# A change to a kernel

A Trainium2 kernel in raw Bass. Each change is traced through the code before it is run; then its result is given, and at the end why.

## The inputs

The reference program's inputs, by name, type and shape:

~~~text
x: float32 [1250, 512]
src: int32 [41250]
dst: int32 [41250]
edge_attr_4: float32 [41250, 4]
edge_attr_8: float32 [41250, 8]
L0_gnn_W_up0: float32 [128, 128]
L0_gnn_W_up1: float32 [128, 128]
L0_gnn_W_mlp1: float32 [8, 64]
L0_gnn_W_mlp2: float32 [64, 64]
L0_gnn_W_mlp3: float32 [64, 64]
L0_gnn_W_mlp4: float32 [64, 512]
L0_gnn_W_out0: float32 [256, 128]
L0_gnn_W_out1: float32 [256, 128]
L0_mix_Wq: float32 [512, 512]
L0_mix_bq: float32 [512]
L0_mix_Wk: float32 [512, 512]
L0_mix_bk: float32 [512]
L0_mix_Wv: float32 [512, 512]
L0_mix_bv: float32 [512]
L0_mix_Wl: float32 [512, 512]
L0_mix_bl: float32 [512]
L0_ffn_ln_g: float32 [512]
L0_ffn_ln_b: float32 [512]
L0_ffn_w_r: float32 [8, 512]
L0_ffn_b_r: float32 [8]
L0_ffn_W1: float32 [8, 512, 2048]
L0_ffn_b1: float32 [8, 2048]
L0_ffn_W2: float32 [8, 2048, 512]
L0_ffn_b2: float32 [8, 512]
L1_gnn_W1: float32 [512, 1024]
L1_gnn_b1: float32 [1024]
L1_gnn_W2: float32 [1024, 512]
L1_gnn_b2: float32 [512]
L1_mix_w_qkv: float32 [512, 1536]
L1_mix_w_out: float32 [512, 512]
L1_mix_b_out: float32 [512]
L1_mix_ln_scale: float32 [512]
L1_ffn_router_w: float32 [11, 512]
L1_ffn_W1: float32 [6, 512, 341]
L1_ffn_b1: float32 [6, 341]
L1_ffn_W2: float32 [6, 341, 512]
L1_ffn_b2: float32 [6, 512]
~~~

## The kernel

This version passes the check below. Parts that the changes do not touch are left out, as marked.

~~~python
import math
from contextlib import ExitStack
import concourse.bass as bass
from concourse import mybir
P = 128
F32 = mybir.dt.float32
BF16 = mybir.dt.bfloat16
F16 = mybir.dt.float16
F32R = mybir.dt.float32r
I32 = mybir.dt.int32
ALU = mybir.AluOpType
ACT = mybir.ActivationFunctionType
AX_X = mybir.AxisListType.X
RMAX = bass.bass_isa.ReduceOp.max
SILU_2MOM = 1.679177
# ... lines 16 to 19 left out
        self.turn, self.used, self.at = 0, [0] * banks, {}
# ... lines 21 to 31 left out
def graph_block_kernel(nc, A, out):
    N, D = A["x"].shape
    E = A["src"].shape[0]
    NT = -(-N // P)
    NP = NT * P
    C = D // P
    MUL = A["L0_gnn_W_up0"].shape[0]
    HID = A["L0_gnn_W_mlp2"].shape[0]
    R = A["edge_attr_8"].shape[1]
    Y = A["edge_attr_4"].shape[1]
    J = 4
# ... lines 43 to 54 stand in the diff
    HALVES = 4
    EU = HALVES * 2 * P
    EDGE_UNITS = -(-(E + GRAIN) // EU)
    assert (E // GRAIN + 1) * GRAIN + EU <= EPAD
# ... lines 59 to 62 left out
    QUANTITIES = 10
# ... lines 64 to 68 left out
    with ctx:
        def sb(name, shape, dt=F32):
            return ctx.enter_context(nc.sbuf_tensor(name, shape, dt))
        def sem(name):
            return ctx.enter_context(nc.semaphore(name))
# ... lines 74 to 76 left out
        edge_in = dram("edge_in", (EPAD, R))
# ... lines 78 to 80 left out
        ident = sb("ident", [P, P])
# ... lines 82 to 104 left out
        big_a = sb("big_a", [P, NT * NP])
        with ExitStack() as overlay:
            shid_lo = overlay.enter_context(nc.sbuf_tensor("shid_lo", [P, 2, SC, TG], F32R))
        H1 = A["L1_gnn_b1"].shape[0]
        HC = H1 // P
        GW2_FIRST = 5
# ... lines 111 to 116 stand in the diff
        k_rows = big_b[:, 0:NT * D].rearrange("p (t d) -> p t d", d=D)
        v_rows = big_b[:, NT * D:2 * NT * D].rearrange("p (t d) -> p t d", d=D)
        msg_rows = big_b[:, 0:NT * QUANTITIES * MUL].rearrange("p (t d) -> p t d", d=QUANTITIES * MUL)
# ... lines 120 to 130 stand in the diff
            w2_lo = sb_r("w2_lo", [P, 2, D])
        with ExitStack() as overlay:
            overlay.enter_context(nc.sbuf_tensor("ahead_of_z", [P, NT * D], F32R))
            z_hi = overlay.enter_context(nc.sbuf_tensor("z_hi", [P, NT, D], F32R))
        with ExitStack() as overlay:
            z2_rest = overlay.enter_context(nc.sbuf_tensor("z2_rest", [P, HC, NP], F32R))
        wide = sb("wide", [P, 5 * C * D])
        def weight(region, i):
            return region[:, i * C * D:(i + 1) * C * D].rearrange("p (c d) -> p c d", d=D)
        spare_a, spare_b = big_a[:, 2 * NT * D:], big_b[:, 2 * NT * D:]
        w_rows = {"Wk": weight(wide, 0), "Wv": weight(wide, 1), "Wl": weight(wide, 2), "Wq": weight(big_a, 0)}
        w_T = {"Wk": weight(wide, 3), "Wv": weight(wide, 4), "Wl": weight(spare_a, 0)}
        m2, m3 = weight(wide, 0), weight(wide, 1)
        mix_bias = sb("mix_bias", [P, D])
        w_up = sb("w_up", [P, 2, MUL])
# ... lines 146 to 152 stand in the diff
        w_out = sb("w_out", [P, 2, 2, MUL])
        dst_int = sb("dst_int", [P, UNITS, J], I32)
        src_int = sb("src_int", [P, UNITS, J], I32)
        edge_y = spare_b[:, 0:UNITS * J * Y].rearrange("p (u k) -> p u k", u=UNITS)
        class Space:
            def __init__(self, region):
                self.region, self.used = region, 0
            def take(self, n):
                self.used += n
                assert self.used <= self.region.shape[-1]
                return self.region[:, self.used - n:self.used]
# ... lines 164 to 174 left out
        src_low = record_space.take(UNITS * J).bitcast(I32).rearrange("p (u j) -> p u j", j=J)
        src_f = record_space.take(UNITS * J).rearrange("p (u j) -> p u j", j=J)
        records = big_a[:, C * D:C * D + REC_UNITS * J * REC].rearrange("p (u j k) -> p u j k", j=J, k=REC)
        assert C * D + REC_UNITS * J * REC <= NT * D
        table_space = Space(table[:, NP // 2:])
        node_steps = table_space.take(NT * STEPS).rearrange("p (a n) -> p a n", a=NT)
# ... lines 181 to 190 stand in the diff
        record = [edge_space2.take(2 * REC).rearrange("p (j k) -> p j k", j=2) for q in range(HALVES)]
        hot = [edge_space2.take(2 * GRAIN).rearrange("p (j n) -> p j n", j=2) for q in range(HALVES)]
        hot_y = [edge_space2.take(2 * Y * GRAIN).rearrange("p (j y n) -> p j y n", j=2, y=Y) for q in range(HALVES)]
        hot_low = [edge_space2.take(P).bitcast(BF16).rearrange("p (j n) -> p j n", j=2) for q in range(HALVES)]
        hot_step = [edge_space2.take(NT * STEPS).bitcast(BF16).rearrange("p (j a n) -> p j a n", j=2, a=NT) for q in range(HALVES)]
        block_steps = [edge_space2.take(NT * STEPS).rearrange("p (a n) -> p a n", a=NT) for k in range(2)]
        msg_stage = [edge_space2.take(3 * MUL) for k in range(2)]
        adj_stage = [edge_space2.take(NT * STEPS).rearrange("p (a n) -> p a n", a=NT) for k in range(2)]
        edge_space2.take(max(0, mlp_space.used - edge_space2.used))
        first_record = [edge_space2.take(2 * REC).rearrange("p (j k) -> p j k", j=2) for q in range(2)]
        edge_space3 = Space(big_b)
        prod = [edge_space3.take(2 * 8 * MUL).rearrange("p (j c u) -> p j c u", j=2, c=8) for q in range(HALVES)]
# ... lines 203 to 208 stand in the diff
        ring = BankRing(8)
        ring.plan([("wT", w, c) for w in ("Wk", "Wv", "Wl") for c in range(C)])
# ... lines 211 to 235 left out
        loads = {}
# ... lines 237 to 244 left out
        padding_ready = sem("padding_ready")
# ... lines 246 to 250 left out
        sender_stored = sem("sender_stored")
# ... lines 252 to 263 stand in the diff
        w4_ready = sem("w4_ready")
        hi_ready = sem("hi_ready")
        record_loaded = [sem(f"record_loaded{q}") for q in range(HALVES)]
        records_ready = sem("records_ready")
        records_stored = sem("records_stored")
        gathered = [sem(f"gathered{q}") for q in range(HALVES)]
# ... lines 270 to 456 left out
        for g, turn in enumerate(TURN_TILES):
# ... lines 458 to 543 left out
        def _(sp):
            sp.wait_ge(padding_ready, 1)
# ... lines 546 to 558 left out
            sp.dma_start(edge_in[0:E, :].rearrange("(a b) r -> a (b r)", a=split),
                         A["edge_attr_8"].rearrange("(a b) r -> a (b r)", a=split)).then_inc(loads["edge_in"], 16)
            sp.wait_ge(padding_ready, 2)
            zero_row = zeros16[0:1, :].bitcast(F32)
            for e0 in range(E, EPAD, D // 2 // R):
                n = min(D // 2 // R, EPAD - e0)
# ... lines 565 to 573 stand in the diff
                sp.dma_start(w_mlp3[half, half], A["L0_gnn_W_mlp3"]).then_inc(loads["mlp"], 16)
                sp.dma_start(w_mlp4[half, :], A["L0_gnn_W_mlp4"]).then_inc(loads["mlp"], 16)
            for k in range(2):
                sp.dma_start(w_out[:, k, :, :], A[f"L0_gnn_W_out{k}"].rearrange("(c p) v -> p c v", p=P))\
                    .then_inc(loads["mlp"], 16)
# ... lines 579 to 590 left out
                             zeros16[:, :].bitcast(F32).unsqueeze(1).to_broadcast([P, TILES - sure, D // 2])).then_inc(tokens_zeroed, 16)
            sp.wait_ge(records_ready, 1)
# ... lines 593 to 598 stand in the diff
            sp.wait_ge(records_stored, 16)
            sp.wait_ge(products_done, 8)
            first = sp.value_load(span[0:1, 0, 0:1], min_val=0, max_val=XPAD - P)
# ... lines 602 to 617 stand in the diff
                sp.dma_start(h3_slot[q][:, :, :].bitcast(F32),
                             edge_hidden[:, q % 2, :, :, x].rearrange("h t c x -> (t c) h x"))\
                    .then_inc(half_loaded[q], 16)
            def record_load(q, s, x):
                sp.wait_ge(gathered[q], s * 32)
                sp.sem_inc(loop_entered, 1)
                sp.wait_ge(hot_y_ready, s * 4 + q + 1)
                sp.wait_ge(hot_low_ready, s * 4 + q + 1)
                sp.wait_ge(step_ready, s * 4 + q + 1)
# ... lines 627 to 634 stand in the diff
                first = sp.value_load(span[0:1, 0, bass.ds(b, 1)], min_val=0, max_val=XPAD - P)
                sp.reg_mov(at, first)
                with sp.Fori(0, block_units(sp, b)) as u:
                    s = next_step(sp, step)
                    for c in range(2):
                        x0 = sp.snap(at, min_val=0, max_val=XPAD - P)
                        for q in (2 * c, 2 * c + 1):
                            hidden_load(q, s, bass.ds(x0, P))
                            record_load(q, s, bass.ds(x0, P))
                        sp.reg_add(at, at, P)
            s = next_step(sp, step)
            for q in range(2):
                hidden_load(q, s, slice(0, P))
                record_load(q, s, slice(0, P))
            sp.wait_ge(padding_ready, 4)
            sp.wait_ge(msg_flushed, NB + 2)
            for t in range(NT):
                last_block = min((t * P + P - 1) // BLOCK, NB - 1)
                for k in range(2):
                    sp.wait_ge(msg_stored[k], 64 * (1 + (last_block + 2 - k) // 2))
# ... lines 655 to 658 left out
            def spread(dst, name, what):
                sp.dma_start(dst, A[name].rearrange("(a d) -> a d", a=1).to_broadcast([P, A[name].shape[0]]))\
                    .then_inc(loads[what], 16)
            filled(sp, ("routersT",))
            sp.dma_start(expert_b2[:, :], A["L0_ffn_b2"]).then_inc(loads["expert_b2"], 16)
            sp.wait_ge(padding_ready, 5)
            sp.dma_start(bias_rows[0:HC, :], A["L1_gnn_b1"].rearrange("(c f) -> c f", f=P)).then_inc(loads["biases"], 16)
            flat_b1 = A["L1_ffn_b1"].rearrange("e f -> (e f)")
            sp.dma_start(bias_rows[HC:HC + SC - 1, :], flat_b1[0:(SC - 1) * P].rearrange("(c f) -> c f", f=P))\
                .then_inc(loads["biases"], 16)
            sp.dma_start(bias_rows[HC + SC - 1:HC + SC, 0:hidden_rows(SC - 1)],
                         flat_b1[(SC - 1) * P:SE * SF].rearrange("(c f) -> c f", c=1)).then_inc(loads["biases"], 16)
            def expert_weights(a, e, part):
                if part in (1, "1 first", "1 last"):
                    src = A["L0_ffn_W1"][bass.ds(e, 1), :, :] if not isinstance(e, int) else A["L0_ffn_W1"][e:e + 1, :, :]
                    src = src.rearrange("e (c p) f -> p (e c) f", p=P)
                    if part != "1 last":
                        sp.dma_start(ew1[a][:, 0:C // 2, :], src[:, 0:C // 2, :]).then_inc(ew1_loaded[a], 16)
                    if part != "1 first":
                        sp.dma_start(ew1[a][:, C // 2:, :], src[:, C // 2:, :]).then_inc(ew1_loaded[a], 16)
                else:
                    src = A["L0_ffn_W2"][bass.ds(e, 1), :, :] if not isinstance(e, int) else A["L0_ffn_W2"][e:e + 1, :, :]
                    src = src.rearrange("e (c p) d -> p (e c) d", p=P)
                    if part != "hi":
                        sp.dma_start(ew2_lo[a], src[:, 0:HALF, :]).then_inc(ew2_loaded[a], 16)
                    if part != "lo":
                        sp.dma_start(ew2_hi[a], src[:, HALF:FC, :]).then_inc(ew2_loaded[a], 16)
# ... lines 686 to 712 left out
            sp.dma_start(grid(big_b, a0, GW2_FIRST, D), gw2_rows[:, 0:GW2_FIRST, :]).then_inc(loads["gw1"], 16)
# ... lines 714 to 720 left out
            sp.dma_start(grid(big_b, 0, HC - GW2_FIRST, D), gw2_rows[:, GW2_FIRST:, :]).then_inc(loads["gw2_last"], 16)
# ... lines 722 to 733 left out
            sp.dma_start(grid(big_b, SHID_END, SC - 1 - SW2_FIRST, D), full_chunks[:, SW2_FIRST:, :]).then_inc(loads["sw2"], 16)
# ... lines 735 to 741 left out
            sp.wait_ge(out_stored, 16 * NT)
        @block.gpsimd
# ... lines 744 to 750 stand in the diff
            nc.gpsimd.iota(iota_nodes[:, :], [[1, NP]], base=0, channel_multiplier=0,
                           allow_small_or_imprecise_dtypes=True)
# ... lines 753 to 772 left out
            for tab, a, w in ((dst_int[:, :, :], A["dst"], 1), (src_int[:, :, :], A["src"], 1),
# ... lines 774 to 776 left out
                if q:
                    pool.dma_start(tab[0:q, FULL, :], a[FULL * U * w:(FULL * U + q * J) * w]
                                   .rearrange("(p k) -> p k", k=J * w)).then_inc(loads["edge_tables"], 16)
# ... lines 780 to 786 left out
            if rest:
                pool.dma_start(dst_groups[E // per_row:E // per_row + 1, 0:rest], A["dst"][E - rest:E].rearrange("(p k) -> p k", p=1))\
# ... lines 789 to 792 left out
            nc.gpsimd.tensor_copy(ident16[:, :], ident[:, :]).then_inc(consts_ready, 1)
# ... lines 794 to 808 stand in the diff
            def gather(q, indices):
                for j in range(2):
                    nc.gpsimd.indirect_dma_start(
                        out=sent[q][:, j, :], out_offset=None, in_=sender_table,
                        in_offset=bass.IndirectOffsetOnAxis(ap=indices[j], axis=0),
# ... lines 814 to 819 left out
            pool.sem_inc(hot_y_ready, 8)
# ... lines 821 to 824 left out
            with pool.Fori(0, NB) as b:
                with pool.Fori(0, block_units(pool, b)) as u:
                    s = next_step(pool, step)
                    for q in range(HALVES):
# ... lines 829 to 831 left out
                        pool.sem_inc(loop_entered, 1)
# ... lines 833 to 835 left out
                        pool.wait_ge(record_loaded[ahead], s * 16 + (q + 2) // HALVES * 16)
                        pool.wait_ge(products_done, s * 4 + q + 3)
                        pool.sem_inc(loop_entered, 1)
                        gather(ahead, record_senders(ahead))
            nc.gpsimd.memset(bias_rows, 0.0).then_inc(padding_ready, 1)
# ... lines 841 to 870 left out
            def tiles(start, end):
                with pool.Fori(start, end) as t:
                    pool.wait_ge(tile_transposed, t + 2)
                    pool.sem_inc(loop_entered, 1)
                    pool.dma_start(tile_rows, tokens_sorted[bass.ds(t * P + 2 * P, P), :]).then_inc(tile_loaded, 16)
                    pool.wait_ge(tile_out_ready, t + 2)
                    pool.sem_inc(loop_entered, 1)
                    pool.dma_start(mixed_sorted[bass.ds(t * P, P), :], tile_out).then_inc(tile_stored, 16)
                    pool.wait_ge(tile_stored, t * 16 + 16)
                    pool.sem_inc(tile_out_free, 1)
# ... lines 881 to 892 left out
        def _(act):
            def deviations(n, dst=rstd):
                act.wait_ge(stats_ready, n + 1)
                nc.scalar.activation(dst[:, :], meanvar[:, :, 1], ACT.Sqrt).then_inc(std_ready, 1)
# ... lines 897 to 905 left out
            for t in range(NT):
                full, free = filled(act, ("sender", t))
                nc.scalar.activation(sender_rows[:, t, :], full, ACT.Copy, scale=MUL ** -0.5).then_inc(free, 1)
# ... lines 909 to 912 left out
            nc.scalar.activation(kv_T[HD:P, :, HD:P], full[HD:P, :, HD:P], ACT.Copy, scale=N ** -0.5).then_inc(free, 1)
# ... lines 914 to 927 left out
            def spread(dst, name, what):
                act.dma_start(dst, A[name].rearrange("(a d) -> a d", a=1).to_broadcast([P, A[name].shape[0]]))\
# ... lines 930 to 950 stand in the diff
            for k in range(2):
                act.sem_inc(msg_stored[k], 64)
# ... lines 953 to 958 left out
            def block_steps_of(b, k):
                act.wait_ge(block_steps_ready, b + 1)
                act.sem_inc(loop_entered, 1)
# ... lines 962 to 970 left out
            def block_flush(i, k, s):
                act.wait_ge(scatter_done, s * 4 + HALVES + 4)
# ... lines 973 to 977 left out
            def block_store(b, k):
                act.wait_ge(msg_flushed, b + 3)
                act.sem_inc(loop_entered, 1)
                at = 0
                for g, n in enumerate((3, 2, 2, 3)):
                    act.dma_start(msg_dram[bass.ds(b * BLOCK, BLOCK), at * MUL:(at + n) * MUL],
                                  msg_stage[k][g * GRAIN:g * GRAIN + BLOCK, 0:n * MUL]).then_inc(msg_stored[k], 16)
# ... lines 985 to 1008 left out
            act.sem_inc(loop_entered, 1)
# ... lines 1010 to 1015 left out
            def messages(t):
# ... lines 1017 to 1019 left out
                nc.scalar.activation(msg_T[:, t % 2, 0:D], full, ACT.Copy, scale=alpha).then_inc(free, 1)
# ... lines 1021 to 1054 left out
            def tile_T_half(n):
                act.wait_ge(tile_transposed, n)
                for c in range(C // 2, C):
                    last = nc.scalar.activation(tile_T[:, c, :], tile_psum(c), ACT.Identity,
                                                scale=ln_g[:, c, :], bias=ln_b[:, c, :])
                last.then_inc(tile_T_half_ready, 1)
            act.wait_ge(tiles_ready, 1)
            act.sem_inc(gelu_done, UP_BANKS)
# ... lines 1063 to 1083 left out
            for t in range(NT + 1):
                if t < NT:
                    root(t)
                if t:
                    act.wait_ge(ln_ready[3], t)
                    nc.scalar.activation(z_hi[:, t - 1, :], xn2_rows[:, t - 1, :], ACT.Copy, scale=dinv[:, t - 1:t]).then_inc(z_ready, 1)
# ... lines 1090 to 1094 left out
            def sums(t):
# ... lines 1096 to 1098 left out
                nc.scalar.activation(ah_rows[:, t % 2, :], full, ACT.Copy, scale=dinv[:, t:t + 1]).then_inc(free, 1)
# ... lines 1100 to 1112 left out
            for t in range(NT):
                full, _ = filled(act, ("y2", t))
                nc.scalar.activation(z2_hi[:, t, :], full, ACT.Copy, scale=dinv[:, t:t + 1]).then_inc(z_ready, 1)
# ... lines 1116 to 1136 left out
            for c in range(C):
                full, free = filled(act, ("m5", c))
                nc.scalar.activation(m5[:, c, :], full, ACT.Copy, scale=k_scale[:, c:c + 1]).then_inc(free, 1)
# ... lines 1140 to 1156 left out
            def sw2_leading(g, j):
# ... lines 1158 to 1164 left out
                nc.scalar.activation(w2_hi[0:r, j % 2, :], sw2[j][0:r, :], ACT.Copy, scale=hidden_w[0:r, j:j + 1]).then_inc(sw2_hi_ready, 1)
# ... lines 1166 to 1185 left out
        def _(dve):
            steps = [0]
            def settle(ins):
                steps[0] += 1
                ins.then_inc(dve_step, 1)
                dve.wait_ge(dve_step, steps[0])
            def layer_norm(src, dst, n):
# ... lines 1193 to 1205 left out
                for t in range(NT):
                    nc.vector.tensor_scalar(dst[:, t, :], src[:, t, :], meanvar[:, t, 0:1], rstd[:, t:t + 1],
                                            ALU.subtract, ALU.mult).then_inc(ln_ready[n], 1)
# ... lines 1209 to 1257 left out
            nc.vector.tensor_tensor(drawn[:, :, :, Y + 1], src_f, drawn[:, :, :, Y], ALU.subtract).then_inc(records_ready, 1)
            dve.wait_ge(loads["mix_b"], 64)
            for t in range(NT):
                for w, b, dst in (("Wk", "bk", k_rows), ("Wv", "bv", v_rows)):
                    full, free = filled(dve, (w, t))
                    nc.vector.tensor_tensor(dst[:, t, :], full, b_row[b][:, :], ALU.add).then_inc(free, 1)
            full, free = filled(dve, ("mix_bias",))
            nc.vector.tensor_tensor(mix_bias[:, :], full, b_row["bl"][:, :], ALU.add).then_inc(free, 1)
            drained(dve, ("mix_bias",))
            for t in range(NT):
# ... lines 1268 to 1303 stand in the diff
            dve.sem_inc(adj_turned, 2)
# ... lines 1305 to 1400 left out
            for t in range(NT + 1):
                if t >= 4:
                    add_router_bias(t - 4)
                if t < NT:
# ... lines 1405 to 1407 left out
                    nc.vector.tensor_tensor(v, full[:, MUL:].rearrange("p (m u) -> p m u", m=3), v, ALU.add).then_inc(free, 1)
                    drained(dve, ("conv", t))
                    numbers[t] = moments(x_rows[:, t, :], t, True)
                if t:
                    inverse_roots(t - 1, numbers[t - 1], 2)
                    nc.vector.tensor_scalar(hx_rows[:, t - 1, :], x_rows[:, t - 1, :], meanvar[:, t - 1, 0:1], ln_root[:, t - 1, 1:2],
                                            ALU.subtract, ALU.mult).then_inc(ln_ready[2], 1)
# ... lines 1415 to 1425 left out
            nc.vector.tensor_tensor(gap[:, :], top_val[:, :, 1], top_val[:, :, 0], ALU.subtract).then_inc(gap_ready, 1)
# ... lines 1427 to 1476 left out
            def hidden_rest(t, f):
                dve.wait_ge(gelu_done, t * FC + f + UP_BANKS + 1)
                nc.vector.tensor_tensor(hid_lo[:, f % HID_SLOTS, :], hid[:, f % HID_SLOTS, :], hid_hi[:, f % HID_SLOTS, :].bitcast(F32),
                                        ALU.subtract).then_inc(hid_split, 1)
            def w2_rest(t, a, f):
                w2 = w2_chunk(a, f)
                dve.wait_ge(w2_hi_ready, t * FC + f + 1)
                nc.vector.tensor_tensor(w2_lo[:, f % 2, :], w2, w2_hi[:, f % 2, :].bitcast(F32), ALU.subtract).then_inc(w2_split, 1)
# ... lines 1485 to 1492 left out
            def z_rest(t):
                dve.wait_ge(z_ready, t + 1)
                nc.vector.scalar_tensor_tensor(z_lo[:, t, :], xn2_rows[:, t, :], dinv[:, t:t + 1], z_hi[:, t, :].bitcast(F32),
                                               ALU.mult, ALU.subtract).then_inc(z_split, 1)
            dve.sem_inc(tile_out_ready, 1)
            tile_transposed_out(1)
            dve.sem_inc(tile_out_free, 1)
            with dve.Fori(0, EX // 2) as i:
                bounds = expert_bounds(dve, i)
                for a in range(2):
                    with dve.Fori(bounds[a], bounds[a + 1]) as t:
# ... lines 1504 to 1512 left out
                        nc.vector.tensor_copy(tile_out, psum[:, Y_BANK, :]).then_inc(tile_out_ready, 1)
            for t in range(NT + 1):
# ... lines 1515 to 1518 left out
                if t:
                    u = t - 1
                    inverse_roots(u, numbers[u])
                    nc.vector.tensor_scalar(xn2_rows[:, u, :], x_rows[:, u, :], meanvar[:, u, 0:1], ln_root[:, u, 0:1],
                                            ALU.subtract, ALU.mult).then_inc(ln_ready[3], 1)
# ... lines 1524 to 1526 left out
            for t in range(NT):
                full, free = filled(dve, ("y2", t))
                dve.wait_ge(z_ready, NT + t + 1)
                nc.vector.scalar_tensor_tensor(z2_lo(t), full.rearrange("p (c n) -> p c n", c=C), dinv[:, t:t + 1],
                                               z2_hi[:, t, :].bitcast(F32).rearrange("p (c n) -> p c n", c=C),
                                               ALU.mult, ALU.subtract).then_inc(free, 1)
# ... lines 1533 to 1548 left out
            def queries(t):
                full, free = filled(dve, ("q", t))
                settle(nc.vector.tensor_reduce(q_max[:, :], heads(full), AX_X, ALU.max))
                nc.vector.tensor_tensor(heads(q_rows[:, t, :]), heads(full), q_max[:, :].unsqueeze(2).to_broadcast([P, HEADS, HD]),
                                        ALU.subtract).then_inc(free, 1)
# ... lines 1554 to 1596 left out
            def routing():
                full, free = filled(dve, ("route",))
                settle(nc.vector.tensor_reduce(route_f[:, 0:1], full[0:1, 0:PARTS], AX_X, ALU.max))
                nc.vector.tensor_scalar(route[:, :], full[0:1, 0:PARTS], route_f[:, 0:1], None, ALU.subtract).then_inc(free, 1)
# ... lines 1601 to 1635 left out
            def sw2_rest(g, j):
                r = hidden_rows(j)
                dve.wait_ge(sw2_hi_ready, g * SC + j + 1)
                nc.vector.scalar_tensor_tensor(w2_lo[0:r, j % 2, :], sw2[j][0:r, :], hidden_w[0:r, j:j + 1],
                                               w2_hi[0:r, j % 2, :].bitcast(F32), ALU.mult, ALU.subtract).then_inc(sw2_split, 1)
            for key in ffn_order():
# ... lines 1642 to 1650 left out
                elif key[0] == "up":
# ... lines 1652 to 1654 left out
                    nc.vector.tensor_tensor(shid_lo[0:r, g % 2, j, 0:n], shid_full[0:r, j % SHID_SLOTS, 0:n],
                                            shid_hi[0:r, g % 2, j, 0:n].bitcast(F32), ALU.subtract).then_inc(shid_split, 1)
# ... lines 1657 to 1667 left out
        def _(pe):
# ... lines 1669 to 1704 left out
            for c in range(C):
                for t in range(NT):
                    r = slice(0, rows(t))
                    last = nc.tensor.matmul(out_b[:, c * P:c * P + P], v_rows[r, t, c * P:c * P + P],
# ... lines 1709 to 1716 stand in the diff
            for c in range(C):
                drained(pe, ("m2", c))
# ... lines 1719 to 1732 left out
            for t in range(NT):
                out_b, full = claim(pe, ("mix", t))
                for c in range(C):
                    last = nc.tensor.matmul(out_b, xn_T[:, c, tile_cols[t]], m3[:, c, :], start=(c == 0), stop=(c == C - 1))
# ... lines 1737 to 1765 stand in the diff
                    last = nc.tensor.matmul(tile_w[q % 2][:, j, :], h3_slot[q][:, j, :], w4_lo[:, :], start=False, stop=True)
                last.then_inc(weights_done, 1)
            pe.sem_inc(weights_done, 8)
            pe.sem_inc(scatter_done, 8)
            pe.wait_ge(padding_ready, 2)
# ... lines 1771 to 1777 left out
            def block_work(b, k):
# ... lines 1779 to 1783 left out
                with pe.Fori(0, units) as u:
                    s = next_step(pe, step)
                    for q in range(HALVES):
                        ahead = (q + 2) % HALVES
                        pe.wait_ge(products_done, s * 4 + q + 5)
                        pe.wait_ge(half_loaded[ahead], s * 16 + (q + 2) // HALVES * 16)
# ... lines 1790 to 1903 left out
            pe.sem_inc(chunk_used, HID_SLOTS)
            with pe.Fori(0, EX // 2) as i:
                bounds = expert_bounds(pe, i)
                for a in range(2):
                    lo, hi = bounds[a:a + 2]
                    pe.wait_ge(ew1_loaded[a], i * 32 + 32)
                    pe.sem_inc(loop_entered, 1)
# ... lines 1911 to 2115 left out
~~~

## The check

Each version is built for the chip and then run in the instruction-level simulator with its race detector on. The run must end, and the outputs must be finite and agree with the reference within bounds. A version can fail by a data race, a semaphore race, a deadlock, NaN or inf, wrong values, a read of memory that it has not written, or a refusal by the build. The simulator fills memory that was never written with NaN and refuses most reads of bytes that still belong to an earlier tile.

## Change 1, to the kernel above

~~~diff
--- before.py
+++ after.py
@@ -43,12 +43,13 @@
     U = J * P
     UNITS = -(-E // U)
     FULL = E // U
-    PAIRS = 3
-    TURNS = -(-UNITS // (2 * PAIRS))
-    EPAD = TURNS * 2 * PAIRS * U
+    RING = 3
+    TURN_UNITS = 4
+    TURNS = -(-UNITS // TURN_UNITS)
+    EPAD = TURNS * TURN_UNITS * U
     XPAD = EPAD // J
     REC = 8
-    REC_UNITS = TURNS * 2 * PAIRS
+    REC_UNITS = TURNS * TURN_UNITS
     GRAIN, BLOCK = 32, 28
     NB = -(-N // BLOCK)
     assert NB % 2 == 1 and (NB - 1) * BLOCK + GRAIN <= NP
@@ -111,6 +112,8 @@
         with ExitStack() as overlay:
             overlay.enter_context(nc.sbuf_tensor("ahead_of_z2", [P, (HC - GW2_FIRST) * D], F32R))
             z2_hi = overlay.enter_context(nc.sbuf_tensor("z2_hi", [P, NT, D], F32R))
+        with ExitStack() as overlay:
+            h3_parts = overlay.enter_context(nc.sbuf_tensor("h3_parts", [P, RING, 2, 2, TURN_UNITS * P], F32R))
         big_b = sb("big_b", [P, NT * NP])
         ln_rows = big_a[:, 0:NT * D].rearrange("p (t d) -> p t d", d=D)
         sender_rows = big_a[:, NT * D:2 * NT * D].rearrange("p (t d) -> p t d", d=D)
@@ -120,11 +123,12 @@
         with ExitStack() as overlay:
             def sb_r(name, shape):
                 return overlay.enter_context(nc.sbuf_tensor(name, shape, F32R))
-            h3_parts = [sb_r(f"h3_parts{a}", [P, 2, 2, 2 * P]) for a in range(PAIRS)]
+            H3_OUT = RING * 2 * TURN_UNITS * P
+            sb_r("ahead_of_slots", [P, H3_OUT])
             h3_slot = [sb_r(f"h3_slot{q}", [P, 2, P]) for q in range(HALVES)]
             w4_hi = sb_r("w4_hi", [P, 4 * MUL])
             w4_lo = sb_r("w4_lo", [P, 4 * MUL])
-            OVERLAY = 2 * PAIRS * 4 * P + HALVES * 2 * P + 2 * 4 * MUL
+            OVERLAY = H3_OUT + HALVES * 2 * P + 2 * 4 * MUL
             W2_HI = A["L0_ffn_W1"].shape[2] // P // 2 * D
             sb_r("ahead_of_w2", [P, 2 * W2_HI - OVERLAY])
             w2_hi = sb_r("w2_hi", [P, 2, D])
@@ -146,7 +150,6 @@
         bq_col = sb("bq_col", [P, C])
         b_row = {n: sb(f"{n}_row", [P, D]) for n in ("bk", "bv", "bl")}
         kv_T = sb("kv_T", [P, C, P])
-        w_mlp1 = sb("w_mlp1", [J * R, 2, 2 * HID])
         w_mlp2 = sb("w_mlp2", [P, P])
         w_mlp3 = sb("w_mlp3", [P, P])
         w_mlp4 = sb("w_mlp4", [P, 4 * MUL])
@@ -181,10 +184,12 @@
         block_base = table_space.take(NB)
         span = table_space.take(2 * NB)[0:1, :].bitcast(I32).rearrange("p (k b) -> p k b", k=2)
         mlp_space = Space(wide[:, OVERLAY:])
-        ea_slot = [mlp_space.take(2 * J * R).rearrange("p (h k) -> p h k", h=2) for a in range(PAIRS)]
-        ea_T = [mlp_space.take(2 * P)[0:J * R, :] for a in range(PAIRS)]
-        h_slot = [mlp_space.take(4 * P) for a in range(PAIRS)]
-        h3_out = [mlp_space.take(4 * P) for a in range(PAIRS)]
+        ea_slot = [mlp_space.take(TURN_UNITS * J * R).rearrange("p (u k) -> p u k", u=TURN_UNITS) for a in range(RING)]
+        ea_T = [mlp_space.take(P) for a in range(RING)]
+        w_mlp1 = mlp_space.take(2 * 2 * 2 * HID).rearrange("p (w q m) -> p w q m", w=2, q=2)
+        mlp_space2 = Space(big_b[:, RING * 4 * TURN_UNITS * P:(NT - 1) * QUANTITIES * MUL])
+        h_slot = [mlp_space2.take(2 * TURN_UNITS * P).rearrange("p (k x) -> p k x", k=2) for a in range(RING)]
+        h3_out = [wide[:, a * 2 * TURN_UNITS * P:(a + 1) * 2 * TURN_UNITS * P].rearrange("p (q x) -> p q x", q=2) for a in range(RING)]
         edge_space = Space(xn_T[:, :, :].rearrange("p c n -> p (c n)")[:, 2 * D:])
         sent = [edge_space.take(2 * D).rearrange("p (j d) -> p j d", j=2) for q in range(HALVES)]
         edge_space2 = Space(wide[:, OVERLAY:])
@@ -203,6 +208,11 @@
         msg_T = wide[:, 0:4 * D].rearrange("p (k n) -> p k n", k=2)
         assert edge_space.used <= C * NP - 2 * D and max(mlp_space.used, edge_space2.used) <= 5 * C * D - OVERLAY
         psum = ctx.enter_context(nc.psum_tensor("psum", [P, 8, 512], F32))
+        halves = [slice(0, HID), slice(HID, 2 * HID)]
+        def layer_banks(n):
+            return psum[:, n % RING * 2:n % RING * 2 + 2, :]
+        def ea_bank(n):
+            return psum[:, 6 + n % 2, 0:P]
         msg_psum = [psum[:, k, 0:3 * MUL] for k in range(2)]
         adj_psum = [psum[:, 2 + k, 0:NT * STEPS] for k in range(2)]
         tile_w = [psum[:, 4 + 2 * q:6 + 2 * q, :] for q in range(2)]
@@ -252,12 +262,12 @@
         reach_ready = sem("reach_ready")
         reach_max_ready = sem("reach_max_ready")
         span_ready = sem("span_ready")
-        ea_loaded = [sem(f"ea_loaded{a}") for a in range(PAIRS)]
-        ea_transposed = [sem(f"ea_transposed{a}") for a in range(PAIRS)]
+        ea_loaded = [sem(f"ea_loaded{a}") for a in range(RING)]
+        ea_transposed = sem("ea_transposed")
         ea_T_ready = sem("ea_T_ready")
-        layer_done = [sem(f"layer_done{a}") for a in range(PAIRS)]
-        silu_done = [sem(f"silu_done{a}") for a in range(PAIRS)]
-        h3_stored = [sem(f"h3_stored{a}") for a in range(PAIRS)]
+        layer_done = [sem(f"layer_done{k}") for k in range(3)]
+        silu_done = [sem(f"silu_done{k}") for k in range(3)]
+        h3_stored = [sem(f"h3_stored{a}") for a in range(RING)]
         first_records_loaded = sem("first_records_loaded")
         h3_split = sem("h3_split")
         half_loaded = [sem(f"half_loaded{q}") for q in range(HALVES)]
@@ -565,9 +575,6 @@
                 sp.dma_start(edge_in[e0:e0 + n, :].rearrange("(a b) r -> a (b r)", a=1), zero_row[:, 0:n * R])\
                     .then_inc(loads["edge_in"], 16)
             sp.wait_ge(padding_ready, 3)
-            for j in range(J):
-                sp.dma_start(w_mlp1[R * j:R * j + R, j // 2, HID * (j % 2):HID * (j % 2) + HID], A["L0_gnn_W_mlp1"])\
-                    .then_inc(loads["mlp"], 16)
             for j in range(2):
                 half = slice(HID * j, HID * j + HID)
                 sp.dma_start(w_mlp2[half, half], A["L0_gnn_W_mlp2"]).then_inc(loads["mlp"], 16)
@@ -593,6 +600,12 @@
             record_rows = edge_records.rearrange("(x j) k -> x (j k)", j=J)
             sp.dma_start(record_rows.rearrange("(u p) k -> p u k", p=P),
                          records.rearrange("p u j k -> p u (j k)")).then_inc(records_stored, 16)
+            sp.wait_ge(padding_ready, 4)
+            for u in range(TURN_UNITS):
+                for j in range(J):
+                    row = (u * J + j) * R
+                    sp.dma_start(w_mlp1[row:row + R, u % 2, j // 2, HID * (j % 2):HID * (j % 2) + HID], A["L0_gnn_W_mlp1"])\
+                        .then_inc(loads["mlp"], 16)
             def record_cols(q):
                 return slice(q % 2 * 2 * REC, (q % 2 + 1) * 2 * REC)
             sp.wait_ge(span_ready, 1)
@@ -602,16 +615,14 @@
             for q in range(2):
                 sp.dma_start(first_record[q].rearrange("p j k -> p (j k)"),
                              record_rows[bass.ds(first, P), record_cols(q)]).then_inc(first_records_loaded, 16)
-            for a in range(PAIRS):
-                sp.sem_inc(h3_stored[a], 32)
             hidden_cols = edge_hidden.rearrange("h q t c x -> h c (q t) x")
-            with sp.Fori(0, TURNS) as i:
-                for a in range(PAIRS):
-                    sp.wait_ge(h3_split, i * PAIRS + a + 4)
-                    for h in range(2):
-                        sp.dma_start(hidden_cols[h, :, :, bass.ds(i * (2 * PAIRS * P) + 2 * a * P, 2 * P)],
-                                     h3_parts[a][h * HID:(h + 1) * HID, :, :, :].rearrange("p q t x -> p (q t) x").bitcast(F32))\
-                            .then_inc(h3_stored[a], 16)
+            for n in range(TURNS):
+                a = n % RING
+                sp.wait_ge(h3_split, n + 1)
+                for h in range(2):
+                    sp.dma_start(hidden_cols[h, :, :, n * TURN_UNITS * P:(n + 1) * TURN_UNITS * P],
+                                 h3_parts[h * HID:(h + 1) * HID, a, :, :, :].rearrange("p q t x -> p (q t) x").bitcast(F32))\
+                        .then_inc(h3_stored[a], 16)
             def hidden_load(q, s, x):
                 sp.wait_ge(weights_done, s * 4 + q + 1)
                 sp.sem_inc(loop_entered, 1)
@@ -627,8 +638,8 @@
                 sp.sem_inc(loop_entered, 1)
                 sp.dma_start(record[q].rearrange("p j k -> p (j k)"),
                              record_rows[x, record_cols(q)]).then_inc(record_loaded[q], 16)
-            for a in range(PAIRS):
-                sp.wait_ge(h3_stored[a], 32 + TURNS * 32)
+            for a in range(RING):
+                sp.wait_ge(h3_stored[a], len(range(a, TURNS, RING)) * 32)
             step = step_counter(sp, "sp_step")
             at = sp.alloc_register("sp_at")
             with sp.Fori(0, NB) as b:
@@ -744,7 +755,6 @@
         def _(pool):
             nc.gpsimd.memset(x_rows[:, NT - 1, :], 0.0).then_inc(padding_ready, 1)
             nc.gpsimd.memset(zeros16[:, :], 0.0).then_inc(padding_ready, 1)
-            nc.gpsimd.memset(w_mlp1[:, :, :], 0.0)
             nc.gpsimd.memset(w_mlp2[:, :], 0.0)
             nc.gpsimd.memset(w_mlp3[:, :], 0.0).then_inc(padding_ready, 1)
             nc.gpsimd.memset(ident[:, :], 0.0).then_inc(ident_zeroed, 1)
@@ -794,15 +804,16 @@
             pool.wait_ge(reach_ready, 1)
             nc.gpsimd.partition_all_reduce(reach_all, reach, P, RMAX).then_inc(reach_max_ready, 1)
             pool.wait_ge(loads["edge_in"], 16 * (1 + PAD_DMAS))
-            with pool.Fori(0, TURNS) as i:
-                for a in range(PAIRS):
-                    pool.wait_ge(ea_transposed[a], i + 1)
-                    pool.dma_start(ea_slot[a][:, :, :], edge_in.rearrange("(u p j) r -> u p (j r)", p=P, j=J)
-                                 [bass.ds(i * (2 * PAIRS) + 2 * a, 2), :, :].rearrange("u p k -> p u k"))\
-                        .then_inc(ea_loaded[a], 16)
+            pool.wait_ge(ea_transposed, RING)
+            nc.gpsimd.memset(w_mlp1, 0.0).then_inc(padding_ready, 1)
+            for n in range(TURNS):
+                pool.wait_ge(ea_transposed, max(RING, n + 1))
+                pool.dma_start(ea_slot[n % RING][:, :, :], edge_in.rearrange("(u p j) r -> u p (j r)", p=P, j=J)
+                               [n * TURN_UNITS:(n + 1) * TURN_UNITS, :, :].rearrange("u p k -> p u k"))\
+                    .then_inc(ea_loaded[n % RING], 16)
             pool.wait_ge(records_ready, 1)
             nc.gpsimd.memset(msg_rows[P - GRAIN:P, NT - 1, :], 0.0).then_inc(padding_ready, 1)
-            pool.wait_ge(padding_ready, 4)
+            pool.wait_ge(padding_ready, 5)
             pool.wait_ge(sender_stored, 16)
             pool.wait_ge(span_ready, 1)
             pool.wait_ge(products_done, 8)
@@ -930,21 +941,23 @@
                     .then_inc(loads[what], 16)
             spread(router_bias[:, :], "L0_ffn_b_r", "router_bias")
             spread(b_row["bl"][:, :], "L1_gnn_b2", "router_bias")
-            for a in range(PAIRS):
-                act.sem_inc(silu_done[a], 3)
-            with act.Fori(0, TURNS) as i:
-                for layer in range(3):
-                    for a in range(PAIRS):
-                        act.wait_ge(layer_done[a], i * 3 + layer + 4)
-                        dst = h_slot[a][:, :]
-                        src = psum[:, 2 * a + 1, :]
-                        if layer == 2:
-                            act.wait_ge(h3_split, i * PAIRS + a + 1)
-                            dst = h3_out[a]
-                        scale = R ** -0.5 if layer == 0 else SILU_2MOM * HID ** -0.5
-                        nc.scalar.activation(dst, src, ACT.Silu, scale=scale).then_inc(silu_done[a], 1)
+            def silu(layer, n):
+                if not 0 <= n < TURNS:
+                    return
+                act.wait_ge(layer_done[layer], n + 1)
+                dst = h_slot[n % RING]
+                if layer == 2:
+                    dst = h3_out[n % RING]
+                    if n >= RING:
+                        act.wait_ge(h3_split, n - RING + 1)
+                scale = R ** -0.5 if layer == 0 else SILU_2MOM * HID ** -0.5
+                nc.scalar.activation(dst, layer_banks(n), ACT.Silu, scale=scale).then_inc(silu_done[layer], 1)
+            for n in range(TURNS + 2):
+                silu(2, n - 2)
+                silu(1, n - 1)
+                silu(0, n)
             act.wait_ge(span_ready, 1)
-            act.wait_ge(h3_split, PAIRS * (1 + TURNS))
+            act.wait_ge(h3_split, TURNS)
             act.sem_inc(step_ready, 8)
             act.sem_inc(msg_flushed, 2)
             act.sem_inc(adj_flushed, 2)
@@ -1268,36 +1281,34 @@
                 settle(nc.vector.tensor_tensor(x_rows[:, t, :], x_rows[:, t, :], mix_bias[:, :], ALU.add))
                 full, free = filled(dve, ("mix", t))
                 nc.vector.tensor_tensor(x_rows[:, t, :], full, x_rows[:, t, :], ALU.add).then_inc(free, 1)
-            dve.wait_ge(loads["mlp"], 16 * (J + 8))
+            dve.wait_ge(loads["mlp"], 16 * (TURN_UNITS * J + 8))
             settle(nc.vector.tensor_copy(w4_hi[:, :], w_mlp4[:, :]))
             nc.vector.tensor_tensor(w4_lo[:, :], w_mlp4[:, :], w4_hi[:, :].bitcast(F32), ALU.subtract).then_inc(w4_ready, 1)
-            def edge_inputs(a, turn, layers):
-                dve.wait_ge(ea_transposed[a], turn + 2)
-                dve.wait_ge(layer_done[a], layers)
-                nc.vector.tensor_copy(ea_T[a][:, :], psum[0:J * R, 2 * a, 0:2 * P]).then_inc(ea_T_ready, 1)
-            def split_hidden(a, turn, layers):
-                dve.wait_ge(silu_done[a], layers)
-                dve.wait_ge(h3_stored[a], turn * 32 + 32)
-                out_pair = h3_out[a].rearrange("p (q x) -> p q x", q=2)
-                settle_turn(nc.vector.tensor_copy(h3_parts[a][:, :, 0, :], out_pair), a, turn)
-                nc.vector.tensor_tensor(h3_parts[a][:, :, 1, :], out_pair, h3_parts[a][:, :, 0, :].bitcast(F32), ALU.subtract)\
+            def edge_inputs(n):
+                dve.wait_ge(ea_transposed, RING + n + 1)
+                if n >= RING:
+                    dve.wait_ge(layer_done[0], n - RING + 1)
+                nc.vector.tensor_copy(ea_T[n % RING], ea_bank(n)).then_inc(ea_T_ready, 1)
+            def split_hidden(n):
+                a = n % RING
+                dve.wait_ge(silu_done[2], n + 1)
+                if n >= RING:
+                    dve.wait_ge(h3_stored[a], n // RING * 32)
+                nc.vector.tensor_copy(h3_parts[:, a, :, 0, :], h3_out[a]).then_inc(hi_ready, 1)
+                dve.wait_ge(hi_ready, n + 1)
+                nc.vector.tensor_tensor(h3_parts[:, a, :, 1, :], h3_out[a], h3_parts[:, a, :, 0, :].bitcast(F32), ALU.subtract)\
                     .then_inc(h3_split, 1)
-            def settle_turn(ins, a, turn):
-                ins.then_inc(hi_ready, 1)
-                dve.wait_ge(hi_ready, turn * PAIRS + a + 1)
             dve.sem_inc(hot_low_ready, 8)
             dve.sem_inc(products_done, 8)
-            for a in range(PAIRS):
-                dve.sem_inc(h3_split, 1)
-                edge_inputs(a, 0, 1)
-            with dve.Fori(0, TURNS - 1) as i:
-                for a in range(PAIRS):
-                    edge_inputs(a, i + 1, i * 3 + 4)
-                for a in range(PAIRS):
-                    split_hidden(a, i, i * 3 + 6)
-            for a in range(PAIRS):
-                split_hidden(a, TURNS - 1, (TURNS - 1) * 3 + 6)
-            dve.wait_ge(h3_split, PAIRS * (1 + TURNS))
+            edge_inputs(0)
+            for n in range(TURNS):
+                if n + 1 < TURNS:
+                    edge_inputs(n + 1)
+                if n >= 2:
+                    split_hidden(n - 2)
+            for n in range(TURNS - 2, TURNS):
+                split_hidden(n)
+            dve.wait_ge(h3_split, TURNS)
             dve.wait_ge(records_stored, 16)
             nc.vector.memset(adj_stage[1], 0.0)
             settle(nc.vector.memset(adj_T[:, :, N // BLOCK * BLOCK:], 0.0))
@@ -1709,8 +1720,7 @@
                                             k_rows[r, t, c * P:c * P + P], start=(t == 0), stop=(t == NT - 1))
             last.then_inc(full, 1)
             drained(pe, ("kvT",))
-            for a in range(PAIRS):
-                pe.sem_inc(ea_transposed[a], 1)
+            pe.sem_inc(ea_transposed, RING)
             for c in range(C):
                 out_b, full = claim(pe, ("m2", c))
                 nc.tensor.matmul(out_b, kv_T[:, c, :], w_T["Wl"][:, c, :], start=True, stop=True).then_inc(full, 1)
@@ -1737,29 +1747,56 @@
                 last.then_inc(full, 1)
             for b in range(8):
                 pe.wait_ge(bank_free[b], before_edges[b])
-            pe.wait_ge(loads["mlp"], 16 * (J + 8))
-            for a in range(PAIRS):
-                pe.sem_inc(layer_done[a], 3)
-            with pe.Fori(0, TURNS) as i:
-                for a in range(PAIRS):
-                    pe.wait_ge(ea_loaded[a], i * 16 + 16)
-                    pe.wait_ge(silu_done[a], i * 3 + 3)
-                    for h in range(2):
-                        last = nc.tensor.transpose(psum[0:J * R, 2 * a, h * P:h * P + P], ea_slot[a][:, h, :], ident[:, :])
-                    last.then_inc(ea_transposed[a], 1)
-                for a in range(PAIRS):
-                    pe.wait_ge(ea_T_ready, i * PAIRS + a + 1)
+            pe.wait_ge(loads["mlp"], 16 * (TURN_UNITS * J + 8))
+            def edge_inputs(n):
+                if n >= TURNS:
+                    return
+                pe.wait_ge(ea_loaded[n % RING], n // RING * 16 + 16)
+                if n >= 2:
+                    pe.wait_ge(ea_T_ready, n - 1)
+                for u in range(TURN_UNITS):
+                    last = nc.tensor.matmul(ea_bank(n)[u * J * R:(u + 1) * J * R, :], ea_slot[n % RING][:, u, :], ident[:, :],
+                                            start=True, stop=True)
+                last.then_inc(ea_transposed, 1)
+            def layer_1(n):
+                if not 0 <= n < TURNS:
+                    return
+                pe.wait_ge(ea_T_ready, n + 1)
+                if n >= RING:
+                    pe.wait_ge(silu_done[2], n - RING + 1)
+                for w in range(2):
                     for q in range(2):
-                        last = nc.tensor.matmul(psum[:, 2 * a + 1, q * 2 * P:(q + 1) * 2 * P], w_mlp1[:, q, :], ea_T[a][:, :],
-                                                start=True, stop=True)
-                    last.then_inc(layer_done[a], 1)
-                for layer, w in ((1, w_mlp2), (2, w_mlp3)):
-                    for a in range(PAIRS):
-                        pe.wait_ge(silu_done[a], i * 3 + 3 + layer)
-                        nc.tensor.matmul(psum[:, 2 * a + 1, :], w[:, :], h_slot[a][:, :], start=True, stop=True)\
-                            .then_inc(layer_done[a], 1)
-            for a in range(PAIRS):
-                pe.wait_ge(silu_done[a], 3 + 3 * TURNS)
+                        for k in range(2):
+                            part = slice(k * 2 * J * R, (k + 1) * 2 * J * R)
+                            last = nc.tensor.matmul(layer_banks(n)[:, k, (q * 2 + w) * P:(q * 2 + w + 1) * P], w_mlp1[part, w, q, :],
+                                                    ea_T[n % RING][part, :], start=True, stop=True)
+                last.then_inc(layer_done[0], 1)
+            def layer_2(n):
+                if not 0 <= n < TURNS:
+                    return
+                pe.wait_ge(silu_done[0], n + 1)
+                for q, h in ((0, 0), (1, 1), (1, 0), (0, 1)):
+                    rows_of, out_of = halves[h], halves[q]
+                    hidden = h_slot[n % RING].rearrange("p k (q x) -> p k q x", q=2)[rows_of, :, q, :]
+                    last = nc.tensor.matmul(layer_banks(n)[out_of, h, :].rearrange("p (k x) -> p k x", k=2),
+                                            w_mlp2[rows_of, rows_of], hidden, start=True, stop=True)
+                last.then_inc(layer_done[1], 1)
+            def layer_3(n):
+                if not 0 <= n < TURNS:
+                    return
+                pe.wait_ge(silu_done[1], n + 1)
+                for q, h in ((0, 0), (1, 1), (1, 0), (0, 1)):
+                    rows_of, out_of = halves[q], halves[h]
+                    last = nc.tensor.matmul(layer_banks(n)[out_of, q, :], w_mlp3[rows_of, rows_of], h_slot[n % RING][rows_of, h, :],
+                                            start=True, stop=True)
+                last.then_inc(layer_done[2], 1)
+            edge_inputs(0)
+            for n in range(TURNS + 2):
+                edge_inputs(n + 1)
+                layer_3(n - 2)
+                layer_2(n - 1)
+                layer_1(n)
+            pe.wait_ge(silu_done[2], TURNS)
             def tile_weights(q):
                 for j in range(2):
                     nc.tensor.matmul(tile_w[q % 2][:, j, :], h3_slot[q][:, j, :], w4_hi[:, :], start=True, stop=False)
~~~

### Trace

1. The diff in order.
 - Constants: PAIRS gives way to RING=3 and TURN_UNITS=4; EPAD and REC_UNITS follow.
 - `h3_parts` moves to one overlay at the start of `big_b`. `w_mlp1` moves from its own tensor to `mlp_space`. `ea_slot` and `ea_T` are reshaped. `h_slot` moves to `mlp_space2` in `big_b`, and `h3_out` to the start of `wide`.
 - PSUM: `layer_banks` uses banks 0-5 and `ea_bank` uses banks 6-7.
 - Semaphores: one `ea_transposed`; `layer_done` and `silu_done` are now per layer.
 - SP: the `w_mlp1` loads come later, after `padding_ready` 4; the stores are unrolled.
 - Pool: the `w_mlp1` memset moves and gains an increment of `padding_ready`; the pool's own wait goes from 4 to 5.
 - ACT, DVE and PE: unrolled three-deep pipelines with new 64-row matmuls.

2. Sizes. `conv` splits D into MUL plus 3*MUL, so D=4*MUL. `wide` holds 5*C*D and must hold OVERLAY. With D=512 and MUL=128, `wide` is 10240 columns. The old OVERLAY was 3072+1024+1024=5120. The new H3_OUT is 3*2*512=3072, so OVERLAY stays 5120. `mlp_space` now takes 3*128+3*128+512=1280, below the old 4032. `h3_parts` takes 3*2*2*512=6144 columns and `h_slot` another 3072, ending at column 9216 of `big_b`. `msg_rows` must fit, so NP>=1280 and NT>=10, and the limit (NT-1)*1280 is at least 11520. It fits.

3. Transposes. For u=3 the output is `ea_bank(n)[96:128, :]`, the stationary operand is [128, 32] and the moving one is ident [128, 128]. Output starts 0, 32, 64 and 96 are column tiles that the Trainium skill allows (TensorE page). The row group is the same for all four, and each has start=True with no accumulation. Legal.

4. Layer 1. `part` for k=1 is rows 64-127, which hold units 2 and 3. The load `row = (u * J + j) * R` with `u % 2` and `j // 2` fills matching blocks, and the memset supplies zeros elsewhere. Do different row tiles meet in one bank? k selects the bank, so rows 0-63 write bank 2a and rows 64-127 write bank 2a+1. No meeting.

5. Layers 2 and 3. In layer 2, h gives both the row tile and the bank; in layer 3, q gives both. Again each row tile has its own bank. The layer 2 moving operand is [64, 2, 256], 512 columns, and its output is one full bank. The final order of columns is k, w, x, which is u*128+x, with partitions holding h and the bank holding q. The store `h3_parts[h * HID:(h + 1) * HID, a, ...]` agrees.

6. Pipeline by hand.
 - n=0: the pool waits `ea_transposed` 3, primed by PE, and loads slot 0. PE transposes and brings the count to 4, DVE waits 3+0+1=4 and copies, and PE runs layer 1.
 - n=3: the pool waits 4, so turn 0 is transposed before slot 0 is reloaded. DVE waits `layer_done[0]` 1 before rewriting `ea_T[0]`. PE waits `silu_done[2]` 1 before rewriting banks 0-1. ACT waits `h3_split` 1 before rewriting `h3_out[0]`. DVE waits `h3_stored[0]` 3//3*32=32.
 - `ea_bank(n)` waits `ea_T_ready` n-1, so the copy of turn n-2 is done.
 - Last: SP waits for 32 times the number of turns in each ring slot. The totals match.
 A cycle? `layer_1(n)` needs `silu(2, n-3)`, whose `layer_3(n-3)` stands one PE iteration earlier. ACT needs the split of turn n-5 for it. No cycle.

7. Moved memory against its old tenants. `k_rows` and `v_rows` underlie `h3_parts` and `h_slot`, and PE's kvT matmuls are drained before any layer. `m2` and `m3` underlie `h3_out`; the first write waits `layer_done[2]`, behind the mix matmuls on PE. `w_mlp1` covers columns 5888-6400 of `wide`, the end of the Wl rows and the start of the transposed Wk. The pool memset waits `ea_transposed` 3, after `drained(pe, ("kvT",))`. Both were consumed before that, as far as the printed lines show.

8. `prod` starts at column 0 of `big_b` and takes 8192 columns, over `h3_parts`, whose stores SP may still be running. Can DVE write `prod` early? The weights need `half_loaded`, and the records need `record_loaded`; both DMAs follow SP's final `h3_stored` waits. The product lines are left out, but both inputs come after those waits. Closed on the printed lines.

9. `loads["mlp"]`: 16 w_mlp1 DMAs, 6 for mlp2 to mlp4, and 2 for w_out, 24 in all. The waits are 16*(16+8). Agrees. SP waits `padding_ready` 4 after the record store; the pool reaches that memset once edge_in is loaded and kvT drained, neither behind this SP wait. No deadlock.

10. Values of `padding_ready`. Old pool order: x_rows 1, zeros16 2, w_mlp3 3, `msg_rows` 4, `bias_rows` 5. New order: 1, 2, 3, `w_mlp1` 4, `msg_rows` 5, `bias_rows` 6. The diff raises the pool's wait to 5. Were the later SP waits raised as well? The unchanged text has `sp.wait_ge(padding_ready, 4)` before the message loads, and `sp.wait_ge(padding_ready, 5)` before `sp.dma_start(bias_rows[0:HC, :], ...)`. Neither is in the diff.

11. First stale wait. Value 4 no longer covers the `msg_rows` memset. Another route exists: the pool waits `padding_ready` 5 before its gathers, which feed products, scatter and `msg_flushed`, and SP waits `msg_flushed` NB+2. This one is still ordered.

12. Second stale wait. `nc.gpsimd.memset(bias_rows, 0.0).then_inc(padding_ready, 1)` stands after the pool's edge loop and makes the value 6. SP's wait for 5 is already met by the `msg_rows` memset, before the edge loop. Does SP's `msg_stored` wait cover it? That follows products, scatter and ACT's stores; the last needed gathers precede the memset, and nothing in that chain waits on the memset. `filled(sp, ("routersT",))` waits for a PE result. Its producers are left out, and no printed line ties it to a pool instruction after the memset. So SP's DMA and the pool's memset both write `bias_rows` rows 0 to HC-1 with no printed order. If the memset came second it would zero biases, but the missing order is itself a data race.

13. Forecast. The pipeline, row tiles and overlays hold; the riskiest moved access there, `prod` over `h3_parts`, is closed by SP's `h3_stored` waits. The one fault found is the unraised wait for 5 before the `bias_rows` load, expected to be reported as a write-write race on SBUF. What could save it is an order through the omitted producers of `routersT`.

Verdict before the run: it fails with a data race (chance of passing: 22 in 100).

### Result

The version failed with a data race.

~~~text
RaceCondition: Single-core race (core 0)
WRITE(src_int) without proper synchronization with prior op WRITE(src_int) which is Pool instruction #673, but this WRITE is only synchronized with Pool instructions through #670. The current op is SDMA packets on HWDGE queue of SP (qSPDynamicHW) engines 0,1,2,3,4,5,6,7 (#527 on engine 0).
Prior Instruction I-875 :  PL Memset out=[dt.float32@src_int_set+128:[[324, 24], [1, 128]]] mode=Const constant=0  update:S[padding_ready]++1
Current Instruction I-467 :  SP DMACopy wait:S[padding_ready]>=5 out=[dt.float32@src_int_set+128:[[324, 8], [1, 128]]] in=[dt.float32@in_L1_gnn_b1_set:[[128, 8], [1, 128]]] queue=qSPDynamicHW mode=Copy oob_is_err=True cce_op=AluOpType.bypass single_packet=False ant_dge_precooked=True  update:S[biases_loaded]+=16
~~~

## Trying a fix

Step 12 found this fault: I-875, Pool #673, is the 24-row `bias_rows` memset, and I-467 is SP's 8-row load of `L1_gnn_b1` behind `padding_ready` 5. Its wait must be 6. The slip of step 11 is mended too, from 4 to 5.

~~~diff
--- before.py
+++ after.py
@@ -658,5 +658,5 @@
                 hidden_load(q, s, slice(0, P))
                 record_load(q, s, slice(0, P))
-            sp.wait_ge(padding_ready, 4)
+            sp.wait_ge(padding_ready, 5)
             sp.wait_ge(msg_flushed, NB + 2)
             for t in range(NT):
@@ -673,5 +673,5 @@
             filled(sp, ("routersT",))
             sp.dma_start(expert_b2[:, :], A["L0_ffn_b2"]).then_inc(loads["expert_b2"], 16)
-            sp.wait_ge(padding_ready, 5)
+            sp.wait_ge(padding_ready, 6)
             sp.dma_start(bias_rows[0:HC, :], A["L1_gnn_b1"].rearrange("(c f) -> c f", f=P)).then_inc(loads["biases"], 16)
             flat_b1 = A["L1_ffn_b1"].rearrange("e f -> (e f)")
~~~

The `bias_rows` memset makes the sixth increment, so a wait for 6 orders all three bias loads after it. Pool reaches that memset after its edge loop, which needs nothing from SP behind this wait, so no deadlock is expected. The message-load wait reaches 5 before the gathers. What remains is a left-out wait on `padding_ready` with an old value, or a later fault that this race hid. Chance of passing: 84 in 100.

The patched version passed the check.

The run confirms that with waits of 6 and 5 the race is gone and no later fault appears in the simulator; the patched version was not run on a chip. It cures the fault: SP again waits for the `bias_rows` memset. It gives up no part of the change, only the unsafe overlap of that memset and the load. The raise from 4 to 5 was not tested alone, so its need is unproven. No other printed wait on `padding_ready` needs mending.

## Why change 1 failed

A count on a shared semaphore names an event only by its place in the order of increments; the rule comes from the code and the message. In the passing kernel the `bias_rows` memset was the fifth increment, so SP's wait for 5 covered it.

A chip could be harmed: no printed wait puts the memset before the DMA, and the Trainium skill (architecture overview) calls unsynchronised access to the same memory a real hazard. A late memset would zero loaded biases. Neither version was run on a chip, so how often that would happen is not known.

The trace in hindsight. Steps 10 and 12 decided it, and they hold. One false step is step 6, "ACT needs the split of turn n-5": `silu(2, n-3)` waits `h3_split` for n-3-3+1 = n-5 increments, which ends with the split of turn n-6. The absence of a cycle stands.

Step 12's doubt about an order through `routersT`, whose producers are left out, is settled: the checker found none. The patched version also clears the pipeline, row tiles and overlays of steps 3 to 9 in the simulator. Steps 7 and 8 rested partly on left-out lines. Step 11's claim that the first stale wait stays ordered was not run separately.

To carry over. When a change inserts, removes or moves an increment of a semaphore that counts several different events, list the increments in their new order and recheck every wait on it by every engine, including waits far below the edited lines.
